# Second attention layer: residual additions of the projection output and the LayerNorm offset moved from GpSimd arithmetic to accumulating DMAs

A Trainium2 kernel in raw Bass, reviewed for correctness before it was run.

## The reference

~~~python
import numpy as np
import jax
import jax.numpy as jnp
def _softmax(x, axis=-1):
    return jax.nn.softmax(x, axis=axis)
def _gelu(x):
    return jax.nn.gelu(x, approximate=True)
def _silu(x):
    return jax.nn.silu(x)
def _sigmoid(x):
    return jax.nn.sigmoid(x)
def _layernorm(x, axis=-1, eps=1e-05):
    m = jnp.mean(x, axis=axis, keepdims=True)
    v = jnp.var(x, axis=axis, keepdims=True)
    return (x - m) / jnp.sqrt(v + eps)
def _scatter_add(tgt, idx, src, axis=0):
    return tgt.at[idx].add(src)
def _segment_sum(src, seg, n):
    return jax.ops.segment_sum(src, seg, n)
kernel_name = 'mk_adj_preln_d4_adj_r2_3ebd68'
def setup_inputs(seed: int=0):
    np.random.seed(seed)
    _w = jnp.asarray
    def _rec_inputs():
        import jax
        import jax.numpy as jnp
        _gk = jax.random.key(seed)
        x = -0.0002928 + 1 * jax.random.normal(jax.random.fold_in(_gk, 1), (128, 64, 256), jnp.float32)
        _a = jax.random.bernoulli(jax.random.fold_in(_gk, 2), 0.0625, (64, 64))
        _a = jnp.logical_or(_a, jnp.swapaxes(_a, -1, -2))
        _a = jnp.logical_or(_a, jnp.eye(64, dtype=bool))
        _af = _a.astype(jnp.float32)
        adj = _af
        return (x, adj)
    x, adj = _rec_inputs()
    def _L0_gnn_setup():
        import jax, jax.numpy as jnp
        import numpy as np
        B, N, D, H = (4, 1024, 256, 8)
        HD = D // H
        key = jax.random.key(seed)
        ks = jax.random.split(key, 10)
        x = jax.random.normal(ks[0], (B, N, D), dtype=jnp.float32)
        adj = (jax.random.uniform(ks[1], (N, N)) < 0.1).astype(jnp.float32)
        s = 1.0 / np.sqrt(D)
        Wq = jax.random.normal(ks[2], (D, D), dtype=jnp.float32) * s
        Wk = jax.random.normal(ks[3], (D, D), dtype=jnp.float32) * s
        Wv = jax.random.normal(ks[4], (D, D), dtype=jnp.float32) * s
        Wo = jax.random.normal(ks[5], (D, D), dtype=jnp.float32) * s
        bq = jnp.zeros((D,), jnp.float32)
        bk = jnp.zeros((D,), jnp.float32)
        bv = jnp.zeros((D,), jnp.float32)
        bo = jnp.zeros((D,), jnp.float32)
        return {'x': x, 'adj': adj, 'Wq': Wq, 'bq': bq, 'Wk': Wk, 'bk': bk, 'Wv': Wv, 'bv': bv, 'Wo': Wo, 'bo': bo}
    _L0_gnn_all = _L0_gnn_setup()
    _L0_gnn_in = {k: v for k, v in _L0_gnn_all.items() if k in ('Wq', 'bq', 'Wk', 'bk', 'Wv', 'bv', 'Wo', 'bo')}
    del _L0_gnn_all
    def _L1_gnn_setup():
        import jax, jax.numpy as jnp
        import numpy as np
        B, N, D, H = (16, 1025, 256, 8)
        LN_EPS = 1e-05
        def _make_mask(key, n):
            n_proto = n - 1
            adj = jax.random.bernoulli(key, 0.03, (n_proto, n_proto)).astype(jnp.float32)
            adj = jnp.clip(adj + adj.T + jnp.eye(n_proto, dtype=jnp.float32), 0.0, 1.0)
            mask = jnp.zeros((n, n), dtype=jnp.float32)
            mask = mask.at[0, :].set(1.0).at[:, 0].set(1.0)
            mask = mask.at[1:, 1:].set(adj)
            return mask
        key = jax.random.key(seed)
        ks = jax.random.split(key, 7)
        s = 1.0 / np.sqrt(D)
        return {'x': jax.random.normal(ks[0], (B, N, D), dtype=jnp.float32), 'w_qkv': jax.random.uniform(ks[1], (D, 3 * D), dtype=jnp.float32, minval=-s, maxval=s), 'w_proj': jax.random.uniform(ks[2], (D, D), dtype=jnp.float32, minval=-s, maxval=s), 'b_proj': jnp.zeros((D,), dtype=jnp.float32), 'ln_gamma': jnp.ones((D,), dtype=jnp.float32), 'ln_beta': jnp.zeros((D,), dtype=jnp.float32), 'attn_mask': _make_mask(ks[3], N)}
    _L1_gnn_all = _L1_gnn_setup()
    _L1_gnn_in = {k: v for k, v in _L1_gnn_all.items() if k in ('w_qkv', 'w_proj', 'b_proj', 'ln_gamma', 'ln_beta')}
    del _L1_gnn_all
    def _L2_gnn_setup():
        import jax, jax.numpy as jnp
        import numpy as np
        ALPHA = 0.2
        key = jax.random.key(seed)
        k0, k1, k2, k3 = jax.random.split(key, 4)
        B, N, C, F = (64, 512, 256, 256)
        x = jax.random.normal(k0, (B, N, C), dtype=jnp.float32)
        W = jax.random.normal(k1, (C, F), dtype=jnp.float32) * (1.414 / np.sqrt(C + F))
        a = jax.random.normal(k2, (2 * F, 1), dtype=jnp.float32) * (1.414 / np.sqrt(2 * F + 1))
        beta = jnp.ones((1,), dtype=jnp.float32)
        mask = (jax.random.uniform(k3, (N, N)) < 0.3).astype(jnp.float32)
        return {'x': x, 'W': W, 'a': a, 'beta': beta, 'mask': mask}
    _L2_gnn_all = _L2_gnn_setup()
    _L2_gnn_in = {k: v for k, v in _L2_gnn_all.items() if k in ('W', 'a', 'beta')}
    del _L2_gnn_all
    def _L3_gnn_setup():
        import jax, jax.numpy as jnp
        import numpy as np
        B, N, D, T = (64, 128, 256, 3)
        def _lin(v, W, b):
            return jnp.einsum('...i,oi->...o', v, W) + b
        key = jax.random.key(seed)
        ks = jax.random.split(key, 12)
        s2 = 1.0 / np.sqrt(2 * D)
        s1 = 1.0 / np.sqrt(D)
        return {'x': jax.random.normal(ks[0], (B, N, D), jnp.float32), 'in_mat': jax.random.uniform(ks[1], (N, N), jnp.float32) / N, 'out_mat': jax.random.uniform(ks[2], (N, N), jnp.float32) / N, 'w3_w': jax.random.normal(ks[3], (D, 2 * D), jnp.float32) * s2, 'w3_b': jnp.zeros((D,), jnp.float32), 'u3_w': jax.random.normal(ks[4], (D, D), jnp.float32) * s1, 'u3_b': jnp.zeros((D,), jnp.float32), 'w4_w': jax.random.normal(ks[5], (D, 2 * D), jnp.float32) * s2, 'w4_b': jnp.zeros((D,), jnp.float32), 'w5_w': jax.random.normal(ks[6], (D, 2 * D), jnp.float32) * s2, 'w5_b': jnp.zeros((D,), jnp.float32), 'u5_w': jax.random.normal(ks[7], (D, D), jnp.float32) * s1, 'u5_b': jnp.zeros((D,), jnp.float32)}
    _L3_gnn_all = _L3_gnn_setup()
    _L3_gnn_in = {k: v for k, v in _L3_gnn_all.items() if k in ('w3_w', 'w3_b', 'u3_w', 'u3_b', 'w4_w', 'w4_b', 'w5_w', 'w5_b', 'u5_w', 'u5_b')}
    del _L3_gnn_all
    return {'x': x, 'adj': adj, 'L0_gnn_Wq': _L0_gnn_in['Wq'], 'L0_gnn_bq': _L0_gnn_in['bq'], 'L0_gnn_Wk': _L0_gnn_in['Wk'], 'L0_gnn_bk': _L0_gnn_in['bk'], 'L0_gnn_Wv': _L0_gnn_in['Wv'], 'L0_gnn_bv': _L0_gnn_in['bv'], 'L0_gnn_Wo': _L0_gnn_in['Wo'], 'L0_gnn_bo': _L0_gnn_in['bo'], 'L1_gnn_w_qkv': _L1_gnn_in['w_qkv'], 'L1_gnn_w_proj': _L1_gnn_in['w_proj'], 'L1_gnn_b_proj': _L1_gnn_in['b_proj'], 'L1_gnn_ln_gamma': _L1_gnn_in['ln_gamma'], 'L1_gnn_ln_beta': _L1_gnn_in['ln_beta'], 'L2_gnn_W': _L2_gnn_in['W'], 'L2_gnn_a': _L2_gnn_in['a'], 'L2_gnn_beta': _L2_gnn_in['beta'], 'L3_gnn_w3_w': _L3_gnn_in['w3_w'], 'L3_gnn_w3_b': _L3_gnn_in['w3_b'], 'L3_gnn_u3_w': _L3_gnn_in['u3_w'], 'L3_gnn_u3_b': _L3_gnn_in['u3_b'], 'L3_gnn_w4_w': _L3_gnn_in['w4_w'], 'L3_gnn_w4_b': _L3_gnn_in['w4_b'], 'L3_gnn_w5_w': _L3_gnn_in['w5_w'], 'L3_gnn_w5_b': _L3_gnn_in['w5_b'], 'L3_gnn_u5_w': _L3_gnn_in['u5_w'], 'L3_gnn_u5_b': _L3_gnn_in['u5_b']}
def reference(x, adj, L0_gnn_Wq, L0_gnn_bq, L0_gnn_Wk, L0_gnn_bk, L0_gnn_Wv, L0_gnn_bv, L0_gnn_Wo, L0_gnn_bo, L1_gnn_w_qkv, L1_gnn_w_proj, L1_gnn_b_proj, L1_gnn_ln_gamma, L1_gnn_ln_beta, L2_gnn_W, L2_gnn_a, L2_gnn_beta, L3_gnn_w3_w, L3_gnn_w3_b, L3_gnn_u3_w, L3_gnn_u3_b, L3_gnn_w4_w, L3_gnn_w4_b, L3_gnn_w5_w, L3_gnn_w5_b, L3_gnn_u5_w, L3_gnn_u5_b):
    import jax
    import jax.numpy as jnp
    def _L0_gnn_ref(x, adj, Wq, bq, Wk, bk, Wv, bv, Wo, bo):
        import jax, jax.numpy as jnp
        import numpy as np
        B, N, D, H = (4, 1024, 256, 8)
        HD = D // H
        b, n, d = x.shape
        q = (x @ Wq + bq).reshape(b, n, H, HD)
        k = (x @ Wk + bk).reshape(b, n, H, HD)
        v = (x @ Wv + bv).reshape(b, n, H, HD)
        scores = jnp.einsum('bqhd,bkhd->bhqk', q, k) / jnp.sqrt(jnp.float32(HD))
        scores = scores + (1.0 - adj)[None, None, :, :] * -1000000000.0
        attn = jax.nn.softmax(scores, axis=-1)
        out = jnp.einsum('bhqk,bkhd->bqhd', attn, v).reshape(b, n, d)
        return out @ Wo + bo
    def _L1_gnn_ref(x, w_qkv, w_proj, b_proj, ln_gamma, ln_beta, attn_mask):
        import jax, jax.numpy as jnp
        import numpy as np
        B, N, D, H = (16, 1025, 256, 8)
        LN_EPS = 1e-05
        def _make_mask(key, n):
            n_proto = n - 1
            adj = jax.random.bernoulli(key, 0.03, (n_proto, n_proto)).astype(jnp.float32)
            adj = jnp.clip(adj + adj.T + jnp.eye(n_proto, dtype=jnp.float32), 0.0, 1.0)
            mask = jnp.zeros((n, n), dtype=jnp.float32)
            mask = mask.at[0, :].set(1.0).at[:, 0].set(1.0)
            mask = mask.at[1:, 1:].set(adj)
            return mask
        b, n, d = x.shape
        hd = d // H
        scale = hd ** (-0.5)
        qkv = (x @ w_qkv).reshape(b, n, 3, H, hd).transpose(2, 0, 3, 1, 4)
        q, k, v = (qkv[0], qkv[1], qkv[2])
        attn = jnp.einsum('bhnd,bhmd->bhnm', q, k) * scale
        attn = jnp.where(attn_mask[None, None] == 0, -jnp.inf, attn)
        attn = jax.nn.softmax(attn, axis=-1)
        o = jnp.einsum('bhnm,bhmd->bhnd', attn, v).transpose(0, 2, 1, 3).reshape(b, n, d)
        o = o @ w_proj + b_proj
        mu = jnp.mean(o, axis=-1, keepdims=True)
        var = jnp.mean(jnp.square(o - mu), axis=-1, keepdims=True)
        ln = (o - mu) * jax.lax.rsqrt(var + LN_EPS) * ln_gamma + ln_beta
        return o + ln
    def _L2_gnn_ref(x, W, a, beta, mask):
        import jax, jax.numpy as jnp
        import numpy as np
        ALPHA = 0.2
        F_ = W.shape[1]
        h = jnp.einsum('bnc,cf->bnf', x, W)
        a1, a2 = (a[:F_, 0], a[F_:, 0])
        s1 = jnp.einsum('bnf,f->bn', h, a1)
        s2 = jnp.einsum('bnf,f->bn', h, a2)
        e = jax.nn.leaky_relu(s1[:, :, None] + s2[:, None, :], negative_slope=ALPHA)
        e = e * mask[None, :, :]
        att = jax.nn.softmax(e, axis=2)
        h_prime = jnp.einsum('bij,bjf->bif', att, h)
        return jax.nn.elu(h_prime + beta * h)
    def _L3_gnn_ref(x, in_mat, out_mat, w3_w, w3_b, u3_w, u3_b, w4_w, w4_b, w5_w, w5_b, u5_w, u5_b):
        import jax, jax.numpy as jnp
        import numpy as np
        B, N, D, T = (64, 128, 256, 3)
        def _lin(v, W, b):
            return jnp.einsum('...i,oi->...o', v, W) + b
        h = x
        for _ in range(T):
            a_in = jnp.einsum('nm,bmd->bnd', in_mat, h)
            a_out = jnp.einsum('nm,bmd->bnd', out_mat, h)
            av = jnp.concatenate([a_in, a_out], axis=-1)
            z = jax.nn.sigmoid(_lin(av, w3_w, w3_b) + _lin(h, u3_w, u3_b))
            r = jax.nn.sigmoid(_lin(av, w4_w, w4_b) + _lin(h, u3_w, u3_b))
            hv = jnp.tanh(_lin(av, w5_w, w5_b) + _lin(r * h, u5_w, u5_b))
            h = (1.0 - z) * h + z * hv
        return h
    h = jnp.maximum(_layernorm(x, axis=-1), 0.0)
    x = x + _L0_gnn_ref(h, adj, L0_gnn_Wq, L0_gnn_bq, L0_gnn_Wk, L0_gnn_bk, L0_gnn_Wv, L0_gnn_bv, L0_gnn_Wo, L0_gnn_bo)
    h = jnp.maximum(_layernorm(x, axis=-1), 0.0)
    x = x + _L1_gnn_ref(h, L1_gnn_w_qkv, L1_gnn_w_proj, L1_gnn_b_proj, L1_gnn_ln_gamma, L1_gnn_ln_beta, adj)
    h = jnp.maximum(_layernorm(x, axis=-1), 0.0)
    x = x + _L2_gnn_ref(h, L2_gnn_W, L2_gnn_a, L2_gnn_beta, adj)
    h = jnp.maximum(_layernorm(x, axis=-1), 0.0)
    x = x + _L3_gnn_ref(h, adj, adj, L3_gnn_w3_w, L3_gnn_w3_b, L3_gnn_u3_w, L3_gnn_u3_b, L3_gnn_w4_w, L3_gnn_w4_b, L3_gnn_w5_w, L3_gnn_w5_b, L3_gnn_u5_w, L3_gnn_u5_b)
    return x
_drawn_inputs = setup_inputs
def setup_inputs(seed=0):
    import zlib
    import numpy as np
    out = dict(_drawn_inputs(seed))
    spreads = {'L0_gnn_bq': (0.0, 0.778),
     'L0_gnn_bk': (0.0, 0.8),
     'L0_gnn_bv': (0.0, 0.1),
     'L0_gnn_bo': (0.0, 0.1),
     'L1_gnn_b_proj': (0.0, 0.1),
     'L1_gnn_ln_gamma': (1.0, 0.2),
     'L1_gnn_ln_beta': (0.0, 0.1),
     'L3_gnn_w3_b': (0.0, 0.356),
     'L3_gnn_u3_b': (0.0, 0.447),
     'L3_gnn_w4_b': (0.0, 0.8),
     'L3_gnn_w5_b': (0.0, 0.278),
     'L3_gnn_u5_b': (0.0, 0.1)}
    factors = {'L2_gnn_a': 7.924}
    for name, (base, spread) in spreads.items():
        noise = np.random.default_rng([zlib.crc32(name.encode()), seed]).standard_normal(out[name].shape)
        drawn = base * np.exp(spread * noise) if base else spread * noise
        out[name] = jnp.asarray(drawn.astype(out[name].dtype))
    for name, factor in factors.items():
        out[name] = (out[name] * factor).astype(out[name].dtype)
    return out
~~~

## The kernel before

This version passed the check below.

Parts that the change does not touch are left out, as marked.

~~~python
import concourse.bass as bass
from concourse import mybir
from contextlib import ExitStack
import numpy as np
F32 = mybir.dt.float32
F32R = mybir.dt.float32r
ALU = mybir.AluOpType
ACT = mybir.ActivationFunctionType
AX = mybir.AxisListType
B, N, D = 128, 64, 256
HEADS = 8
HD = D // HEADS
P = 128
EPS = 1e-5
ALPHA = 0.2
TILES = B * N // P
CT = 4
CW = CT * P
CHUNKS = TILES // CT
FT = D // P
BANK = 512
STEPS = 3
MASKED = -3e38
# ... lines 24 to 30 left out
def exists(chunk):
    return not isinstance(chunk, int) or 0 <= chunk < CHUNKS
class Phase(ExitStack):
    def __init__(self, nc):
# ... lines 35 to 37 left out
    def semaphore(self, nc, name):
        self.handles.append(nc.alloc_semaphore(name))
# ... lines 40 to 45 left out
class Parts:
    def __init__(self, ctx, nc, name, shape):
        self.hi = ctx.enter_context(nc.sbuf_tensor(name + "_hi", shape, F32R))
        self.lo = ctx.enter_context(nc.sbuf_tensor(name + "_lo", shape, F32R))
# ... lines 50 to 59 left out
def spread_rows(ap, times):
    return ap.rearrange("(a n) -> a n", a=1).to_broadcast([times, ap.shape[0]])
def load_columns(ap):
    return ap.rearrange("(f p) -> p f", p=P)
def attention_phase(nc, x, ident, psum, layers, first_load):
    scores, ring = psum
    R = P // HD
    T = 2 * CHUNKS
    SCALE = float(np.float32(1.0) / np.sqrt(np.float32(HD)))
    with Phase(nc) as ctx:
        def sb(name, shape, dt=F32):
            return ctx.enter_context(nc.sbuf_tensor(f"at_{name}", shape, dt))
        def sem(name):
            return ctx.semaphore(nc, f"at_{name}")
        names = ["q", "k", "v", "o"]
        parts = [{n: Parts(ctx, nc, f"at{l}_w{n}", [P, FT, D]) for n in names} for l in range(2)]
        stage = sb("stage", [P, len(names), FT, D])
        adj2 = sb("adj2", [P, N])
        masks = [sb("mask0", [P, N]), sb("mask1", [P, N])]
        mask_step = sb("mask_step", [P, N])
        out_bias = [sb("out_bias0", [P, D]), sb("out_bias1", [P, D])]
        col_bias = sb("col_bias", [P, 3, FT])
        bv_rows = sb("bv_rows", [P, FT, P])
        gamma = sb("gamma", [P, D])
        beta = sb("beta", [P, D])
        beta_less_one = sb("beta_less_one", [P, D])
        stats = sb("stats", [P, 2 * CT, 6])
        mean_var = sb("mean_var", [P, 2 * CT, 2])
        var_eps = sb("var_eps", [P, 2 * CT])
        minus_mean = sb("minus_mean", [P, 2 * CT])
        rstd = sb("rstd", [P, 2, 2 * CT])
        shift_by = sb("shift_by", [P, 2, 2 * CT])
        minus_half = sb("minus_half", [P, 2 * CT])
        eps = sb("eps", [P, 2 * CT])
        carrier = sb("carrier", [P, 1])
        hn = sb("hn", [P, CT, D])
        hT = Parts(ctx, nc, "at_hT", [P, FT, CW])
        qT = sb("qT", [P, FT, CW])
        kT = sb("kT", [P, FT, CW])
        v = sb("v", [P, 2, CT, D])
        s = sb("s", [P, 2, R, CT, 2, N])
        mx = sb("mx", [P, R, CT * 2])
        total = sb("total", [P, R, CT * 2])
        rtotal = sb("rtotal", [P, R, CT * 2])
        pT = sb("pT", [P, R, CT, P])
        oT = Parts(ctx, nc, "at_oT", [P, FT, CW])
        o = sb("o", [P, 2, CT, D])
        o_n = sb("o_n", [P, 2, CT, D])
        w_loaded = [sem(f"w{n}_loaded") for n in names]
        w1_loaded = sem("w1_loaded")
# ... lines 110 to 121 left out
        rstd_ready = sem("rstd_ready")
        hn_ready = sem("hn_ready")
        xT_ready = sem("xT_ready")
        hT_hi_ready = sem("hT_hi_ready")
        hT_lo_ready = sem("hT_lo_ready")
        qk_ready = sem("qk_ready")
        qk_copied = sem("qk_copied")
        v_ready = sem("v_ready")
        v_copied = sem("v_copied")
        s_ready = sem("s_ready")
        s_masked = sem("s_masked")
        s_max = sem("s_max")
        s_shifted = sem("s_shifted")
        p_exp = sem("p_exp")
        p_total = sem("p_total")
        p_rtotal = sem("p_rtotal")
        p_ready = sem("p_ready")
        pT_ready = sem("pT_ready")
        pT_copied = sem("pT_copied")
        oT_ready = sem("oT_ready")
        oT_hi_ready = sem("oT_hi_ready")
        oT_lo_ready = sem("oT_lo_ready")
        out_ready = sem("out_ready")
        x_biased = sem("x_biased")
        x_done = sem("x_done")
        o_bn = sem("o_bn")
        o_stats_ready = sem("o_stats_ready")
        o_n_ready = sem("o_n_ready")
        o_scaled = sem("o_scaled")
        o_ln_ready = sem("o_ln_ready")
        x_plus_o = sem("x_plus_o")
        x_final = sem("x_final")
        X_CUTS = [0, 1, 3, CHUNKS]
        w0, w1 = layers
        small = [(adj2[0:N, :], w0["adj"]), (adj2[N:P, :], w0["adj"])]
        small += [(col_bias[:, n, :], load_columns(w0[b])) for n, b in enumerate(("bq", "bk", "bv"))]
        small += [(out_bias[0][:], spread_rows(w0["bo"], P)), (out_bias[1][:], spread_rows(w1["bo"], P))]
        small += [(gamma[:], spread_rows(w1["gamma"], P)), (beta[:], spread_rows(w1["beta"], P))]
        def exists(c):
            return not isinstance(c, int) or 0 <= c < T
        def layer_of(c, lay):
            return c // CHUNKS if isinstance(c, int) else lay
        def in_first(c, lay):
            return exists(c) and layer_of(c, lay) == 0
        def in_second(c, lay):
            return exists(c) and layer_of(c, lay) == 1
        def x_of(c, lay, t, width):
            return x[:, bass.ds((c - layer_of(c, lay) * CHUNKS) * CT + t, width), :]
        def iterations(eng, body, last):
            for i in range(-1, 3):
                body(i, i % 2, 0)
            with eng.Fori(0, (CHUNKS - 6) // 2) as j:
                body(j * 2 + 3, 1, 0)
                body(j * 2 + 4, 0, 0)
            for i in range(CHUNKS - 3, CHUNKS + 4):
                body(i, i % 2, 0)
            with eng.Fori(0, (CHUNKS - 6) // 2) as j:
                body(j * 2 + CHUNKS + 4, 0, 1)
                body(j * 2 + CHUNKS + 5, 1, 1)
            for i in range(T - 2, T + last):
                body(i, i % 2, 1)
        with nc.Block() as block:
# ... lines 184 to 200 left out
            def _(pool):
# ... lines 202 to 204 left out
                def norms(i, par, lay):
                    of_x, of_o = exists(i + 2), in_second(i - 3, lay)
                    if not (of_x or of_o):
                        return
# ... lines 209 to 212 left out
                    if of_o:
                        pool.wait_ge(o_stats_ready, i - 3 - CHUNKS + 1)
                    if exists(i):
                        wait(pool, hn_ready, i + 1)
                    pool.tensor_tensor(var_eps[:, cols], mean_var[:, cols, 1], eps[:, cols], ALU.add)\
                        .then_inc(rstd_steps, 1)
                    pool.tensor_scalar(minus_mean[:, cols], mean_var[:, cols, 0], -1.0, 1.0, ALU.mult, ALU.mult)\
                        .then_inc(rstd_steps, 1)
                    pool.wait_ge(rstd_steps, k * 3 + 2)
                    pool.tensor_tensor(rstd[:, par, cols], var_eps[:, cols], minus_half[:, cols], ALU.pow)\
                        .then_inc(rstd_steps, 1)
                    pool.wait_ge(rstd_steps, k * 3 + 3)
                    pool.tensor_tensor(shift_by[:, par, cols], minus_mean[:, cols], rstd[:, par, cols], ALU.mult)\
                        .then_inc(rstd_ready, 1)
                def shift(i, par, r):
                    pool.wait_ge(s_max, i * R + r + 1)
                    sr = s[:, par, r, :, :, :].rearrange("p t m k -> p (t m) k")
                    pool.tensor_tensor(sr, sr, mx[:, r, :].unsqueeze(2).to_broadcast([P, CT * 2, N]),
                                       ALU.subtract).then_inc(s_shifted, 1)
                def normalise(i, par, r):
                    pool.wait_ge(p_rtotal, i * R + r + 1)
                    sr = s[:, par, r, :, :, :].rearrange("p t m k -> p (t m) k")
                    pool.tensor_tensor(sr, sr, rtotal[:, r, :].unsqueeze(2).to_broadcast([P, CT * 2, N]),
                                       ALU.mult).then_inc(p_ready, 1)
                def body(i, par, lay):
                    norms(i, par, lay)
                    if exists(i):
                        shift(i, par, 0)
                        shift(i, par, 1)
                    if in_first(i - 1, lay):
                        if isinstance(i, int) and i == 1:
                            pool.wait_ge(bias_ready, 1)
                        pool.wait_ge(hn_ready, i)
                        xc = x_of(i - 1, lay, 0, CT)
                        pool.tensor_tensor(xc, xc, out_bias[0][:].unsqueeze(1).to_broadcast([P, CT, D]),
                                           ALU.add).then_inc(x_biased, 1)
                    if in_second(i - 3, lay):
                        c = i - 3
                        d = c - CHUNKS
                        op = 1 - par
                        xc = x_of(c, lay, 0, CT)
                        pool.wait_ge(x_done, c * 2 + 2)
                        pool.tensor_tensor(xc, xc, o[:, op, :, :], ALU.add).then_inc(x_plus_o, 1)
                    if exists(i):
                        shift(i, par, 2)
                        shift(i, par, 3)
                    if in_second(i - 3, lay):
                        pool.wait_ge(o_n_ready, d + 1)
                        pool.tensor_tensor(o_n[:, op, :, :], o_n[:, op, :, :],
                                           gamma[:].unsqueeze(1).to_broadcast([P, CT, D]),
                                           ALU.mult).then_inc(o_scaled, 1)
                    if exists(i):
                        for r in range(R):
                            normalise(i, par, r)
                    if in_second(i - 3, lay):
                        c = i - 3
                        d = c - CHUNKS
                        op = 1 - par
                        pool.wait_ge(o_scaled, d + 1)
                        pool.tensor_tensor(o_n[:, op, :, :], o_n[:, op, :, :],
                                           beta_less_one[:].unsqueeze(1).to_broadcast([P, CT, D]),
                                           ALU.add).then_inc(o_ln_ready, 1)
                norms(-2, 0, 0)
                iterations(pool, body, 3)
            @block.scalar
            def _(act):
                def normalise(i, par, lay):
                    act.wait_ge(rstd_ready, i + 3)
                    if exists(i + 1):
                        wait(act, xT_ready, (i + 2) * FT)
                    for t in range(CT):
                        last = act.activation(hn[:, t:t + 1, :], x_of(i + 2, lay, t, 1), ACT.Relu,
                                              bias=shift_by[:, par, t:t + 1], scale=rstd[:, par, t:t + 1])
                    last.then_inc(hn_ready, 1)
                def split_high(c):
                    for f in range(FT):
                        act.wait_ge(xT_ready, c * FT + f + 1)
                        act.activation(hT.hi[:, f, :], ring[:, f, :], ACT.Copy).then_inc(hT_hi_ready, 1)
                def copy_projection(c, n, dst, lay):
                    for m in range(FT):
                        act.wait_ge(qk_ready, c * 2 * FT + n * FT + m + 1)
                        bank = ring[:, (2 + m) if n == 0 else m, :]
                        if layer_of(c, lay) == 0:
                            ins = act.activation(dst[:, m, :], bank, ACT.Identity, bias=col_bias[:, n, m:m + 1])
                        else:
                            ins = act.activation(dst[:, m, :], bank, ACT.Copy)
# ... lines 299 to 308 left out
                def body(i, par, lay):
# ... lines 310 to 314 left out
                    if exists(i + 1):
                        split_high(i + 1)
                    if in_second(i - 3, lay):
                        d = i - 3 - CHUNKS
                        op = 1 - par
                        act.wait_ge(rstd_ready, i + 3)
                        if in_second(i - 5, lay) and not exists(i + 2):
                            act.wait_ge(x_final, d - 1)
                        for t in range(CT):
                            last = act.activation(o_n[:, op, t, :], o[:, op, t, :], ACT.Identity,
                                                  bias=shift_by[:, par, CT + t:CT + t + 1],
                                                  scale=rstd[:, par, CT + t:CT + t + 1])
# ... lines 327 to 348 left out
                    if isinstance(i, int) and i == -1:
                        act.wait_ge(w_loaded[3], 16)
                        act.activation(parts[0]["o"].hi[:], stage[:, 3, :, :], ACT.Copy).then_inc(w_hi_ready, 1)
                        act.activation(bv_rows[:], col_bias[:, 2, :].unsqueeze(2).to_broadcast([P, FT, P]), ACT.Copy)\
                            .then_inc(bv_spread, 1)
                    if isinstance(i, int) and i == CHUNKS - 3:
                        act.wait_ge(w1_loaded, 16 * len(names))
                        for n in range(len(names)):
# ... lines 357 to 365 left out
            def _(dve):
# ... lines 367 to 369 left out
                def x_stats(c, lay):
                    if isinstance(c, int) and c in X_CUTS[:3]:
                        dve.wait_ge(x_loaded[X_CUTS.index(c)], 16)
                    if layer_of(c, lay) == 1:
                        dve.wait_ge(x_done, (c - CHUNKS) * 2 + 2)
                    for t in range(CT):
                        last = dve.bn_stats(stats[:, t, :], x_of(c, lay, t, 1))
                    last.then_inc(bn_done, 1)
                    wait(dve, rstd_ready, c)
# ... lines 379 to 398 left out
                def mask_and_max(i, par, r, lay):
                    dve.wait_ge(s_ready, i + 1)
                    dve.scalar_tensor_tensor(
                        sr(par, r), scores[:, r, :].rearrange("p (a k) -> p a k", k=N), SCALE,
                        masks[layer_of(i, lay)][:].unsqueeze(1).to_broadcast([P, CT * 2, N]),
                        ALU.mult, ALU.add).then_inc(s_masked, 1)
                    dve.wait_ge(s_masked, i * R + r + 1)
                    dve.reduce_max(mx[:, r, :], sr(par, r), AX.X).then_inc(s_max, 1)
# ... lines 407 to 411 left out
                def take_out(c, g, op, lay):
                    dve.wait_ge(out_ready, c * 2 + g + 1)
                    ob = ring[:, 2 + g, :].rearrange("p (t c) -> p t c", t=2)
                    if layer_of(c, lay) == 0:
                        xc = x_of(c, lay, 2 * g, 2)
                        dve.tensor_tensor(xc, xc, ob, ALU.add).then_inc(x_done, 1)
                    else:
                        dve.tensor_tensor(o[:, op, 2 * g:2 * g + 2, :], ob,
                                          out_bias[1][:].unsqueeze(1).to_broadcast([P, 2, D]),
                                          ALU.add).then_inc(x_done, 1)
                def body(i, par, lay):
                    if exists(i + 2):
                        x_stats(i + 2, lay)
                    if exists(i):
                        mask_and_max(i, par, 0, lay)
                        mask_and_max(i, par, 1, lay)
                    if exists(i + 1):
                        for f in range(FT):
                            dve.wait_ge(hT_hi_ready, (i + 1) * FT + f + 1)
                            dve.tensor_tensor(hT.lo[:, f, :], ring[:, f, :], f32(hT.hi[:, f, :]),
                                              ALU.subtract).then_inc(hT_lo_ready, 1)
                    if exists(i):
                        mask_and_max(i, par, 2, lay)
                    if exists(i - 2):
                        c = i - 2
                        if layer_of(c, lay) == 0:
                            dve.wait_ge(x_biased, c + 1)
                        elif in_second(i - 4, lay):
                            dve.wait_ge(x_plus_o, i - 4 - CHUNKS + 1)
                            dve.wait_ge(o_n_ready, i - 4 - CHUNKS + 1)
                        take_out(c, 0, par, lay)
                    if exists(i):
                        mask_and_max(i, par, 3, lay)
                    if exists(i - 2):
                        take_out(i - 2, 1, par, lay)
                    if exists(i - 1):
                        c = i - 1
                        for g in range(2):
                            dve.wait_ge(oT_hi_ready, c * 2 + g + 1)
                            dve.tensor_tensor(
                                oT.lo[:].rearrange("p m (t g q) -> p g t m q", t=CT, g=2)[:, g],
                                ring[:, g, :].rearrange("p (t m q) -> p t m q", t=CT, m=FT),
                                f32(oT.hi[:]).rearrange("p m (t g q) -> p g t m q", t=CT, g=2)[:, g],
                                ALU.subtract).then_inc(oT_lo_ready, 1)
                    if exists(i):
                        for r in range(R):
                            sums(i, par, r)
                    if in_second(i - 2, lay):
                        c = i - 2
                        dve.wait_ge(x_done, c * 2 + 2)
                        o_norm_stats(c, c - CHUNKS, par)
                    if in_second(i - 4, lay):
                        c = i - 4
                        dve.wait_ge(o_ln_ready, c - CHUNKS + 1)
                        dve.wait_ge(x_plus_o, c - CHUNKS + 1)
                        xc = x_of(c, lay, 0, CT)
                        dve.tensor_tensor(xc, xc, o_n[:, par, :, :], ALU.add).then_inc(x_final, 1)
                    if isinstance(i, int) and i == 0:
                        dve.wait_ge(bias_product, 1)
                        dve.tensor_tensor(out_bias[0][:], out_bias[0][:], scores[:, 0, 0:D], ALU.add)\
                            .then_inc(bias_ready, 1)
                    if isinstance(i, int) and i == CHUNKS - 3:
                        split_low(1, range(len(names)))
                    if isinstance(i, int) and i == -1:
                        dve.wait_ge(small_loaded, 16 * len(small))
                        dve.tensor_scalar(mask_step[:], adj2[:], -1.0, 1.0, ALU.mult, ALU.add).then_inc(mask_steps, 1)
                        dve.tensor_scalar(masks[1][:], adj2[:], 0.0, MASKED, ALU.is_equal, ALU.mult)\
                            .then_inc(mask_steps, 1)
                        dve.tensor_scalar(beta_less_one[:], beta[:], 1.0, -1.0, ALU.mult, ALU.add)
                        dve.wait_ge(mask_steps, 2)
                        dve.tensor_scalar(masks[0][:], mask_step[:], -1e9, None, ALU.mult).then_inc(mask_steps, 1)
                        split_low(0, [3])
                        dve.wait_ge(mask_steps, 3)
                x_stats(0, 0)
                split_low(0, range(3))
                iterations(dve, body, 4)
            @block.tensor
            def _(pe):
                def columns(parts_, m):
                    return [pair(parts_, slice(None), k, slice(m * P, (m + 1) * P)) for k in range(FT)]
                hT_moving = [pair(hT, slice(None), k, slice(None)) for k in range(FT)]
                def scores_of(i):
                    for t in range(CT):
                        for g in range(2):
                            tok = slice(t * P + g * N, t * P + (g + 1) * N)
                            for m in range(2):
                                for r in range(R):
                                    rows = slice(r * HD, (r + 1) * HD)
                                    last = pe.matmul(
                                        scores[m * N:(m + 1) * N, r, (2 * t + g) * N:(2 * t + g + 1) * N],
                                        qT[rows, m, tok], kT[rows, m, tok], start=True, stop=True)
                    last.then_inc(s_ready, 1)
                def rows_product(stationary, weight, bank, g, signal, hT_split=None):
# ... lines 505 to 511 left out
                def body(i, par, lay):
# ... lines 513 to 534 left out
                    if exists(i + 1):
                        for f in range(FT):
                            if exists(i - 1):
                                pe.wait_ge(pT_copied, (i - 1) * R + f + 1)
                            pe.wait_ge(hn_ready, i + 2)
                            for t in range(CT):
                                last = pe.transpose(ring[:, f, t * P:(t + 1) * P], hn[:, t, f * P:(f + 1) * P], ident[:])
# ... lines 542 to 570 left out
                    if exists(i + 1):
                        c = i + 1
                        own = parts[layer_of(c, lay)]
                        for n, name in enumerate(("q", "k")):
                            if isinstance(i, int) and i == -1:
                                pe.wait_ge(w_lo_ready, n + 1)
                            if isinstance(c, int) and c == CHUNKS and n == 0:
                                pe.wait_ge(w_lo_ready, 2 * len(names))
                            if n == 0:
# ... lines 580 to 603 left out
def graph_attention_phase(nc, x, ident, psum, a, next_weights):
    wide, ring = psum
    WX = D + 2
    with Phase(nc) as ctx:
        def sb(name, shape, dt=F32):
            return ctx.enter_context(nc.sbuf_tensor(f"l2_{name}", shape, dt))
        def sem(name):
            return ctx.semaphore(nc, f"l2_{name}")
# ... lines 612 to 627 left out
        adj2 = sb("adj2", [P, N])
        beta = sb("beta", [P, 1])
        hw = sb("hw", [P, 2, CT, WX])
        e = sb("e", [P, CT, N])
# ... lines 632 to 669 left out
        rstd_ready = sem("rstd_ready")
        hn_ready = sem("hn_ready")
        xT_ready = sem("xT_ready")
        hT_hi_ready = sem("hT_hi_ready")
        hT_lo_ready = sem("hT_lo_ready")
        BEGIN = 3
        def iterations(eng, body):
            for i in range(-1, BEGIN):
                body(i, i % 2)
            with eng.Fori(0, (CHUNKS - 3 - BEGIN) // 2) as j:
                body(j * 2 + BEGIN, 1)
                body(j * 2 + BEGIN + 1, 0)
            for i in range(CHUNKS - 3, CHUNKS + 1):
                body(i, i % 2)
        with nc.Block() as block:
            @block.sync
            def _(sp):
# ... lines 687 to 690 left out
                for g in range(2):
                    sp.dma_start(adj2[g * N:(g + 1) * N, :], a["adj"]).then_inc(small_loaded, 16)
                sp.dma_start(beta[:], spread_rows(a["L2_gnn_beta"], P)).then_inc(small_loaded, 16)
                next_weights.load(sp)
            @block.gpsimd
            def _(pool):
# ... lines 697 to 700 left out
                def norm(c, q):
                    pool.wait_ge(stats_ready, c + 1)
                    wait(pool, hn_ready, c - 1)
                    pool.tensor_tensor(var_eps[:], mean_var[:, :, 1], eps[:], ALU.add).then_inc(rstd_steps, 1)
                    pool.tensor_scalar(minus_mean[:], mean_var[:, :, 0], -1.0, 1.0, ALU.mult, ALU.mult)\
                        .then_inc(rstd_steps, 1)
                    pool.wait_ge(rstd_steps, c * 3 + 2)
                    pool.tensor_tensor(rstd[:, q, :], var_eps[:], minus_half[:], ALU.pow).then_inc(rstd_steps, 1)
                    pool.wait_ge(rstd_steps, c * 3 + 3)
                    pool.tensor_tensor(shift_by[:, q, :], minus_mean[:], rstd[:, q, :], ALU.mult)\
                        .then_inc(rstd_ready, 1)
                def body(i, par):
                    if exists(i):
                        pool.wait_ge(e_max, i + 1)
                        pool.tensor_tensor(e[:], e[:], mx[:].unsqueeze(2).to_broadcast([P, CT, N]),
                                           ALU.subtract).then_inc(e_shifted, 1)
                    if exists(i + 3):
# ... lines 718 to 722 left out
            def _(act):
                def normalise(c, q):
                    act.wait_ge(rstd_ready, c + 1)
                    wait(act, xT_ready, c * FT)
                    for t in range(CT):
                        last = act.activation(hn[:, t:t + 1, :], x[:, bass.ds(c * CT + t, 1), :], ACT.Relu,
                                              bias=shift_by[:, q, t:t + 1], scale=rstd[:, q, t:t + 1])
                    last.then_inc(hn_ready, 1)
                normalise(0, 0)
                act.wait_ge(wa_steps, 2)
                act.activation(w.hi[:], w_ext[:], ACT.Copy).then_inc(w_hi_ready, 1)
                act.activation(wa2.hi[:], w_ext[:, :, D + 1:D + 2].to_broadcast([P, FT, P]), ACT.Copy)\
                    .then_inc(w_hi_ready, 1)
                def body(i, par):
# ... lines 737 to 761 left out
            def _(dve):
# ... lines 763 to 787 left out
                dve.tensor_tensor(wa2.lo[:], w_ext[:, :, D + 1:D + 2].to_broadcast([P, FT, P]), f32(wa2.hi[:]),
                                  ALU.subtract).then_inc(w_lo_ready, 1)
                dve.tensor_scalar(beta_ident[:], ident[:], beta[:, 0:1], None, ALU.mult).then_inc(beta_ident_ready, 1)
                dve.wait_ge(beta_ident_ready, 1)
                x_stats(1)
                def body(i, par):
                    if exists(i):
# ... lines 795 to 802 left out
                        dve.wait_ge(e_sum, i + 1)
                        dve.scalar_tensor_tensor(e_lrelu[:], e[:], ALPHA, e[:], ALU.mult, ALU.max).then_inc(e_leaky, 1)
                        dve.wait_ge(e_leaky, i + 1)
                        dve.tensor_tensor(e[:], e_lrelu[:], adj2[:].unsqueeze(1).to_broadcast([P, CT, N]), ALU.mult)\
# ... lines 807 to 814 left out
                    if exists(i - 1):
                        c = i - 1
                        for g in range(2):
                            dve.wait_ge(y_read, c * 2 + g + 1)
                            y = wide[:, 2 + g, 0:2 * D].rearrange("p (t c) -> p t c", t=2)
                            xc = x[:, bass.ds(c * CT + 2 * g, 2), :]
                            dve.scalar_tensor_tensor(xc, y, 0.0, xc, ALU.max, ALU.add).then_inc(x_plus_pos, 1)
                    if exists(i):
                        dve.wait_ge(e_exp, i + 1)
# ... lines 824 to 841 left out
                    if exists(i - 1):
# ... lines 843 to 845 left out
                        xc = x[:, bass.ds(c * CT, CT), :]
                        dve.tensor_tensor(xc, xc, y_neg[:], ALU.add).then_inc(x_done, 1)
                iterations(dve, body)
            @block.tensor
            def _(pe):
                hT_moving = [pair(hT, slice(None), k, slice(None)) for k in range(FT)]
                def transpose_x(c):
                    pe.wait_ge(hn_ready, c + 1)
                    for f in range(FT):
                        for t in range(CT):
# ... lines 856 to 893 left out
class RecurrenceWeights:
    def __init__(self, nc, ctx, a):
        self.w = ctx.enter_context(nc.sbuf_tensor("l3_w_stage", [P, 3, FT, 2 * D], F32))
        self.u = ctx.enter_context(nc.sbuf_tensor("l3_u_stage", [P, 2, FT, D], F32))
        self.b = ctx.enter_context(nc.sbuf_tensor("l3_b_stage", [P, 5, FT], F32))
        self.w_loaded = ctx.enter_context(nc.semaphore("l3_w_loaded"))
        self.b_loaded = ctx.enter_context(nc.semaphore("l3_b_loaded"))
# ... lines 901 to 910 left out
def recurrence_phase(nc, x, ident, psum, a, weights, out):
    bank_a, bank_b = psum
    ring, high = bank_b, bank_a
    GROUPS = CHUNKS // 2
    HALVES = 2 * STEPS
    with Phase(nc) as ctx:
        def sb(name, shape, dt=F32):
            return ctx.enter_context(nc.sbuf_tensor(f"l3_{name}", shape, dt))
        def sem(name):
            return ctx.semaphore(nc, f"l3_{name}")
# ... lines 921 to 1028 left out
        with nc.Block() as block:
            @block.sync
            def _(sp):
# ... lines 1032 to 1036 left out
                with sp.Fori(0, CHUNKS) as c:
                    sp.wait_ge(x_done, c * 2 + 2)
                    sp.dma_start(dst[:, bass.ds(c * CT, CT), :], x[:, bass.ds(c * CT, CT), :]).then_inc(stored, 16)
                sp.wait_ge(stored, 16 * CHUNKS)
            @block.gpsimd
            def _(pool):
# ... lines 1043 to 1046 left out
                def norm(c):
                    pool.wait_ge(stats_ready, c + 1)
                    wait(pool, hn_ready, c)
                    pool.tensor_tensor(var_eps[:], mean_var[:, :, 1], eps[:], ALU.add).then_inc(rstd_steps, 1)
                    pool.tensor_scalar(minus_mean[:], mean_var[:, :, 0], -1.0, 1.0, ALU.mult, ALU.mult)\
                        .then_inc(rstd_steps, 1)
                    pool.wait_ge(rstd_steps, c * 3 + 2)
                    pool.tensor_tensor(rstd[:], var_eps[:], minus_half[:], ALU.pow).then_inc(rstd_steps, 1)
                    pool.wait_ge(rstd_steps, c * 3 + 3)
                    pool.tensor_tensor(shift_by[:], minus_mean[:], rstd[:], ALU.mult).then_inc(rstd_ready, 1)
                norm(0)
                with pool.Fori(1, CHUNKS) as c:
                    norm(c)
            @block.scalar
            def _(act):
# ... lines 1062 to 1067 left out
                def normalise(c, q):
                    act.wait_ge(rstd_ready, c + 1)
                    for t in range(CT):
                        last = act.activation(hn[q][:, t:t + 1, :], x[:, bass.ds(c * CT + t, 1), :], ACT.Relu,
                                              bias=shift_by[:, t:t + 1], scale=rstd[:, t:t + 1])
                    last.then_inc(hn_ready, 1)
                def enter(c, me):
                    for f in range(FT):
# ... lines 1076 to 1132 left out
            def _(dve):
# ... lines 1134 to 1148 left out
                for n, (wb, ub) in enumerate(((0, 3), (1, 3), (2, 4))):
                    dve.tensor_tensor(bias[:, n, :], b_stage[:, wb, :], b_stage[:, ub, :], ALU.add).then_inc(b_ready, 1)
                for n, m in enumerate(mats):
                    dve.wait_ge(wT_hi_ready, n + 1)
# ... lines 1153 to 1160 left out
                def leave(c):
                    for q in range(2):
                        dve.wait_ge(final_ready, c * 2 + q + 1)
                        xc = x[:, bass.ds(c * CT + 2 * q, 2), :]
                        dve.tensor_tensor(xc, xc, ring[:, 2 + q, :].rearrange("p (t d) -> p t d", t=2),
                                          ALU.add).then_inc(x_done, 1)
                def body(s):
                    n = s.n
# ... lines 1169 to 1171 left out
                    if not s.first:
                        dve.wait_ge(r_done, n * FT)
                        dve.tensor_tensor(rh[:], r[:], old[:], ALU.mult).then_inc(rh_done, 1)
                        dve.wait_ge(rh_hi_ready, n)
                        dve.tensor_tensor(rhp.lo[:], rh[:], f32(rhp.hi[:]), ALU.subtract).then_inc(rh_lo_ready, 1)
# ... lines 1177 to 1185 left out
                    if not s.first:
                        dve.wait_ge(z_done, n * FT)
                        for m in range(FT):
# ... lines 1189 to 1191 left out
                            dve.wait_ge(hv_minus_h, (n - 1) * FT + m + 1)
                            dve.tensor_tensor(hv[:, m, :], hv[:, m, :], z[:, m, :], ALU.mult).then_inc(hv_gated, 1)
                            dve.wait_ge(hv_gated, (n - 1) * FT + m + 1)
                            dve.tensor_tensor(new[:, m, :], old[:, m, :], hv[:, m, :], ALU.add).then_inc(h_done, 1)
                    if not s.last:
                        dve.wait_ge(hu_copied, (n + 1) * FT)
                        for m in range(FT):
                            dve.wait_ge(r_ready, n * FT + m + 1)
                            dve.tensor_tensor(r[:, m, :], ring[:, m, :], hu[:, m, :], ALU.add).then_inc(r_added, 1)
                    if s.enters is not None:
                        enter(s.enters, s.other)
# ... lines 1203 to 1207 left out
                    if not s.last:
                        for m in range(FT):
                            dve.wait_ge(z_ready, n * FT + m + 1)
                            dve.tensor_tensor(z[:, m, :], high[:, m, :], hu[:, m, :], ALU.add).then_inc(z_added, 1)
                    if s.k == 0 and s.leaves is not None:
                        leave(s.leaves)
# ... lines 1214 to 1217 left out
            def _(pe):
# ... lines 1219 to 1222 left out
                def enter(c, q):
                    pe.wait_ge(hn_ready, c + 1)
                    for f in range(FT):
                        for t in range(CT):
# ... lines 1227 to 1311 left out
def build(nc, a, out):
    with ExitStack() as ctx:
        x = ctx.enter_context(nc.sbuf_tensor("x", [P, TILES, D], F32))
        ident = ctx.enter_context(nc.sbuf_tensor("ident", [P, P], F32))
        scores = ctx.enter_context(nc.psum_tensor("scores", [P, 4, BANK], F32))
        ring = ctx.enter_context(nc.psum_tensor("ring", [P, 4, BANK], F32))
        ident_steps = ctx.enter_context(nc.semaphore("ident_steps"))
# ... lines 1319 to 1341 left out
INPUTS = ["x", "adj", "L0_gnn_Wq", "L0_gnn_bq", "L0_gnn_Wk", "L0_gnn_bk", "L0_gnn_Wv", "L0_gnn_bv",
# ... lines 1343 to 1346 left out
def kernel(**inputs):
# ... lines 1348 to 1353 left out
    for name in INPUTS:
        v = np.ascontiguousarray(inputs[name])
        arrays[f"in_{name}"] = v
        handles[name] = nc.dram_tensor(f"in_{name}", v.shape, mb.dt.from_np(v.dtype), kind="ExternalInput").ap()
    out = nc.dram_tensor("out_x", (B, N, D), mb.dt.float32, kind="ExternalOutput").ap()
# ... lines 1359 to 1362 left out
~~~

## The change

The change takes two full-width elementwise additions per chunk off the GpSimd engine in the second attention layer. The offset `beta_less_one`, widened to `[P, CT, D]`, is added to the residual `x` by an accumulating DMA as soon as the chunk has been normalised. The projection output `o` is added by a second accumulating DMA once it has been copied out of PSUM. GpSimd then keeps only the gamma product, and VectorE adds the scaled LayerNorm term last.

~~~diff
--- before.py
+++ after.py
@@ -81,9 +81,9 @@
         col_bias = sb("col_bias", [P, 3, FT])
         bv_rows = sb("bv_rows", [P, FT, P])
         gamma = sb("gamma", [P, D])
         beta = sb("beta", [P, D])
-        beta_less_one = sb("beta_less_one", [P, D])
+        beta_less_one = sb("beta_less_one", [P, CT, D])
         stats = sb("stats", [P, 2 * CT, 6])
         mean_var = sb("mean_var", [P, 2 * CT, 2])
         var_eps = sb("var_eps", [P, 2 * CT])
         minus_mean = sb("minus_mean", [P, 2 * CT])
@@ -147,9 +147,9 @@
         o_bn = sem("o_bn")
         o_stats_ready = sem("o_stats_ready")
         o_n_ready = sem("o_n_ready")
         o_scaled = sem("o_scaled")
-        o_ln_ready = sem("o_ln_ready")
+        x_plus_beta = sem("x_plus_beta")
         x_plus_o = sem("x_plus_o")
         x_final = sem("x_final")
         X_CUTS = [0, 1, 3, CHUNKS]
         w0, w1 = layers
@@ -245,15 +245,19 @@
                         pool.wait_ge(hn_ready, i)
                         xc = x_of(i - 1, lay, 0, CT)
                         pool.tensor_tensor(xc, xc, out_bias[0][:].unsqueeze(1).to_broadcast([P, CT, D]),
                                            ALU.add).then_inc(x_biased, 1)
+                    if in_second(i - 1, lay):
+                        pool.wait_ge(hn_ready, i)
+                        pool.dma_start(x_of(i - 1, lay, 0, CT), beta_less_one[:], accum_op=ALU.add)\
+                            .then_inc(x_plus_beta, 16)
                     if in_second(i - 3, lay):
                         c = i - 3
                         d = c - CHUNKS
                         op = 1 - par
-                        xc = x_of(c, lay, 0, CT)
                         pool.wait_ge(x_done, c * 2 + 2)
-                        pool.tensor_tensor(xc, xc, o[:, op, :, :], ALU.add).then_inc(x_plus_o, 1)
+                        pool.wait_ge(x_plus_beta, 16 * (d + 1))
+                        pool.dma_start(x_of(c, lay, 0, CT), o[:, op, :, :], accum_op=ALU.add).then_inc(x_plus_o, 16)
                     if exists(i):
                         shift(i, par, 2)
                         shift(i, par, 3)
                     if in_second(i - 3, lay):
@@ -263,16 +267,8 @@
                                            ALU.mult).then_inc(o_scaled, 1)
                     if exists(i):
                         for r in range(R):
                             normalise(i, par, r)
-                    if in_second(i - 3, lay):
-                        c = i - 3
-                        d = c - CHUNKS
-                        op = 1 - par
-                        pool.wait_ge(o_scaled, d + 1)
-                        pool.tensor_tensor(o_n[:, op, :, :], o_n[:, op, :, :],
-                                           beta_less_one[:].unsqueeze(1).to_broadcast([P, CT, D]),
-                                           ALU.add).then_inc(o_ln_ready, 1)
                 norms(-2, 0, 0)
                 iterations(pool, body, 3)
             @block.scalar
             def _(act):
@@ -436,9 +432,9 @@
                         c = i - 2
                         if layer_of(c, lay) == 0:
                             dve.wait_ge(x_biased, c + 1)
                         elif in_second(i - 4, lay):
-                            dve.wait_ge(x_plus_o, i - 4 - CHUNKS + 1)
+                            dve.wait_ge(x_plus_o, 16 * (i - 4 - CHUNKS + 1))
                             dve.wait_ge(o_n_ready, i - 4 - CHUNKS + 1)
                         take_out(c, 0, par, lay)
                     if exists(i):
                         mask_and_max(i, par, 3, lay)
@@ -461,10 +457,10 @@
                         dve.wait_ge(x_done, c * 2 + 2)
                         o_norm_stats(c, c - CHUNKS, par)
                     if in_second(i - 4, lay):
                         c = i - 4
-                        dve.wait_ge(o_ln_ready, c - CHUNKS + 1)
-                        dve.wait_ge(x_plus_o, c - CHUNKS + 1)
+                        dve.wait_ge(o_scaled, c - CHUNKS + 1)
+                        dve.wait_ge(x_plus_o, 16 * (c - CHUNKS + 1))
                         xc = x_of(c, lay, 0, CT)
                         dve.tensor_tensor(xc, xc, o_n[:, par, :, :], ALU.add).then_inc(x_final, 1)
                     if isinstance(i, int) and i == 0:
                         dve.wait_ge(bias_product, 1)
@@ -476,9 +472,10 @@
                         dve.wait_ge(small_loaded, 16 * len(small))
                         dve.tensor_scalar(mask_step[:], adj2[:], -1.0, 1.0, ALU.mult, ALU.add).then_inc(mask_steps, 1)
                         dve.tensor_scalar(masks[1][:], adj2[:], 0.0, MASKED, ALU.is_equal, ALU.mult)\
                             .then_inc(mask_steps, 1)
-                        dve.tensor_scalar(beta_less_one[:], beta[:], 1.0, -1.0, ALU.mult, ALU.add)
+                        dve.tensor_scalar(beta_less_one[:], beta[:].unsqueeze(1).to_broadcast([P, CT, D]), 1.0, -1.0,
+                                          ALU.mult, ALU.add)
                         dve.wait_ge(mask_steps, 2)
                         dve.tensor_scalar(masks[0][:], mask_step[:], -1e9, None, ALU.mult).then_inc(mask_steps, 1)
                         split_low(0, [3])
                         dve.wait_ge(mask_steps, 3)
~~~

## The check

The check is the build for the chip, then a run in the instruction-level simulator with its race detector on. The run must end, and the outputs must be finite and agree with the reference within bounds. The ways it can end:

A. it passes
B. a data race: two accesses to the same memory (SBUF, PSUM or DRAM) that nothing orders, a PSUM bank conflict among them
C. a semaphore race: a wait that different increments can meet, or an increment or clear that is not ordered with a wait and can change what the wait sees
D. deadlock or hang: instructions wait on each other for ever, whether the build finds the cycle, the simulator stops, or the run times out
E. NaN or inf turns up in an output or on the way
F. wrong values: finite, but they differ from the reference by more than the check allows
G. a read of memory that was never written or still holds another tile's data, or an access out of bounds
H. the build refuses the kernel: no space, an operand or instruction that the hardware rules do not allow, or a check of the builder such as low-precision accumulation
I. the chip stops the program with an error

## The review, before the run

**DMA semaphores (highest risk).** `x_plus_beta` and `x_plus_o` are each shared by sixteen DMAs, one per chunk of the second layer. Both are waited on at running multiples of 16.

Take GpSimd at trip i = CHUNKS+3 = 19.
- The offset DMA for chunk 16 was issued at trip 17 and the one for chunk 17 at trip 18.
- The one for chunk 18 is issued in this trip, just above the wait.
- Then comes `pool.wait_ge(x_plus_beta, 16 * (d + 1))` with d = 0, so the wait is for 16.

No wait on `x_plus_beta` precedes this one, so three DMAs may be in flight. They can add 48 in total, and the wait asks for 16. Sixteen can be made of part of each DMA, or of a later one alone.

The Trainium skill (DMA: Bandwidth & Descriptors) says that the engines of one DMA finish independently. It also says that two DMAs in flight on one semaphore can satisfy an earlier wait before the earlier data has landed. The same queue gives no completion order that ties a count of 16 to the first DMA. The o-DMA that follows reads and rewrites the same bytes of `x`, so this wait is the only thing separating two read-modify-writes.

In steady state three are always outstanding: at trip i, chunks i-3, i-2 and i-1. Only the last wait, for 256, equals everything issued.

`x_plus_o` has the same form. VectorE at trip c+4 waits for `16 * (i - 4 - CHUNKS + 1)`. By then GpSimd at its own trip c+4 may already have issued the o-DMA of chunk c+1. That issue needs `s_max`, `x_done` and `x_plus_beta`, but nothing about the o-DMA of chunk c. This wait guards both the reuse of `o[:, op]` in `take_out` and the final add into `x`.

The unchanged code avoids this pattern where it is visible. `x_loaded` has one semaphore per cut and `w_loaded` one per weight. `small_loaded`, `w1_loaded` and `stored` are waited on at their totals.

**First access to x.** The offset DMA writes chunk i-1 after `pool.wait_ge(hn_ready, i)`. That count means chunk i-1 has been normalised, so ScalarE has read it. VectorE's statistics come earlier in the same chain. Layer 0 writes are covered by `x_done`, which `x_stats` waits on. Safe.

**`beta_less_one`.** VectorE writes it at trip -1 with no increment. GpSimd has since waited on many later VectorE increments through `s_max`, and the earlier version relied on the same chain. Safe.

**`o` and `o_n`.** `x_done >= c*2+2` precedes the o-DMA. Slot parity is consistent: `1 - par` at c+3 equals `par` at c+4. `o_scaled` at d+1 properly replaces `o_ln_ready`, since the gamma product is now GpSimd's last write to `o_n`.

**Trip coverage.** GpSimd runs to T+2, so offset DMAs cover chunks 16 to 31 and o-DMAs do too. VectorE runs to T+3 and waits for the last `x_plus_o` value, 256. No increment is missing, so a hang is unlikely.

**Space.** The wider tile adds 3 KiB per partition. The visible attention tensors with `x` and `ident` come to about 191.4 KiB. Adding the 16 KiB of recurrence weights, if they are live too, gives about 207.4 KiB against roughly 208 usable. It fits, though tightly.

**Operand rules.** Accumulating DMA is issued from GpSimd, which the skill requires. Both sides are fp32, with 128 partitions and a contiguous 4 KiB per partition. `16 * (d + 1)` puts the integer to the left of a loop expression, a small build risk.

**Numerics.** The sum is only reassociated. The -1 is still added once and nothing reads `x` in between. Safe.

**Least trusted place:** `pool.wait_ge(x_plus_beta, 16 * (d + 1))`, directly after another DMA on the same semaphore. If the simulator treats one queue's completions as ordered, the version passes.

Chances: A 25%, B 8%, C 58%, D 2%, E 1%, F 1%, G 1%, H 3%, I 1%.

Forecast: C

## The result

The version failed with a semaphore race.

~~~text
SemaphoreRace: Pool (I-483) waits for semaphore $149 at_x_plus_beta >= 16, which can be met by Pool (I-427) (incremented it to 16) and also by Pool (I-480) (incremented it to 48): on hardware the wait may pass after either.
~~~

## The repair

A later version passed the same check. Against the failing version:

~~~diff
--- before.py
+++ after.py
@@ -242,26 +242,31 @@
                     if in_first(i - 1, lay):
                         if isinstance(i, int) and i == 1:
                             pool.wait_ge(bias_ready, 1)
                         pool.wait_ge(hn_ready, i)
                         xc = x_of(i - 1, lay, 0, CT)
                         pool.tensor_tensor(xc, xc, out_bias[0][:].unsqueeze(1).to_broadcast([P, CT, D]),
                                            ALU.add).then_inc(x_biased, 1)
                     if in_second(i - 1, lay):
                         pool.wait_ge(hn_ready, i)
+                        if in_second(i - 2, lay):
+                            pool.wait_ge(x_plus_beta, 16 * (i - 1 - CHUNKS))
                         pool.dma_start(x_of(i - 1, lay, 0, CT), beta_less_one[:], accum_op=ALU.add)\
                             .then_inc(x_plus_beta, 16)
                     if in_second(i - 3, lay):
                         c = i - 3
                         d = c - CHUNKS
                         op = 1 - par
                         pool.wait_ge(x_done, c * 2 + 2)
-                        pool.wait_ge(x_plus_beta, 16 * (d + 1))
+                        if not exists(i - 1):
+                            pool.wait_ge(x_plus_beta, 16 * CHUNKS)
+                        if in_second(i - 4, lay):
+                            pool.wait_ge(x_plus_o, 16 * d)
                         pool.dma_start(x_of(c, lay, 0, CT), o[:, op, :, :], accum_op=ALU.add).then_inc(x_plus_o, 16)
                     if exists(i):
                         shift(i, par, 2)
                         shift(i, par, 3)
                     if in_second(i - 3, lay):
                         pool.wait_ge(o_n_ready, d + 1)
                         pool.tensor_tensor(o_n[:, op, :, :], o_n[:, op, :, :],
                                            gamma[:].unsqueeze(1).to_broadcast([P, CT, D]),
                                            ALU.mult).then_inc(o_scaled, 1)
~~~

## Which parts matter

Each of these was run through the same check:

- only the part of the repair at lines 251 to 251 (from `pool.dma_start(x_of(i - 1, lay, 0, CT), beta_less_one[:], accum_op=ALU`) of the failing version: failed with a semaphore race ("SemaphoreRace: DVE (I-2847) waits for semaphore $150 at_x_plus_o >= 16, which can be met by Pool (I-485) (incremented it to 16) and also by Pool (I-577) (incremented it to 32): on hardware the wait may pass after either.")
- only the part of the repair at lines 258 to 258 (from `pool.wait_ge(x_plus_beta, 16 * (d + 1))`) of the failing version: failed with a data race ("RaceCondition: Single-core race (core 0) / READ(x) without proper synchronization with prior op WRITE(x) that updates at_x_plus_beta to 16, but this READ only waited on at_x_plus_beta >= 0. Both are SDMA packets (numbered per (queue, engine) ring, over the whole run, in the order their producers registered them): prior is packets on SWDGE queue 0 (qPoolDynamic) engines 0,1,2,3,4,5,6,7,8,9,10,11,12,13,14,15 (#0 on engine 0); current is packets on SWDGE queue 0 (qPoolDynamic) engines 0,1,2,3,4,5,6,7,8,9,10,11,12,13,14,15 (#3 on engine 0): same ring (engine")

## Why

**The fault.** Sixteen offset DMAs, one per chunk of the second layer, add 16 each to one semaphore: `.then_inc(x_plus_beta, 16)`. In the failing version GpSimd waits on it only later, before the o-DMA: `pool.wait_ge(x_plus_beta, 16 * (d + 1))`. Nothing keeps a second or third offset DMA from starting before the first is known to be complete.

With CHUNKS = 16, the guard `in_second(i - 1, lay)` is first true at trip 17.
- Trip 17 issues the offset DMA of chunk 16, which raises the count to 16. The tool calls it I-427.
- Trip 18 issues the one for chunk 17, which makes 32 if it comes second.
- Trip 19 issues the one for chunk 18, which makes 48. The tool calls it I-480.
- Further down trip 19, `in_second(i - 3, lay)` is true for the first time with d = 0, and the wait asks for 16. This is I-483.

GpSimd has not waited on `x_plus_beta` before that point, so up to 48 increments may be pending against a wait for 16. The message says just this: the wait "can be met by Pool (I-427)" and "also by Pool (I-480)". So passing it does not show that chunk 16's offset has landed. The o-DMA that follows reads and rewrites the same bytes of `x`.

**A second fault of the same form.** `x_plus_o` is also shared by sixteen DMAs. VectorE waits for `16 * (i - 4 - CHUNKS + 1)` while GpSimd may already have issued the next chunk's o-DMA. The first message does not mention this. The run of line 251 alone shows it: VectorE's wait for 16 can be met by I-485 (to 16) and by I-577 (to 32).

**The repair.**
- Line 251 adds `pool.wait_ge(x_plus_beta, 16 * (i - 1 - CHUNKS))` before each offset DMA but the first. That value is everything issued so far: 16 at trip 18, 32 at trip 19, 240 at trip 32. Only one offset DMA is then in flight, and each value has one way to be reached. With this part alone the `x_plus_beta` message no longer appears and the `x_plus_o` race is reported instead.
- In line 258, `pool.wait_ge(x_plus_o, 16 * d)` does the same for the o-DMAs. The next one starts only when all earlier ones have landed, so VectorE's waits have one meaning. VectorE's lines did not need to change.
- Line 258 also drops the old per-chunk wait. Line 251 now covers it: at trip i it waits for every chunk up to i-2, and the o-DMA is for chunk i-3. At trips 33 and 34 no offset DMA is issued, so `pool.wait_ge(x_plus_beta, 16 * CHUNKS)` takes its place.

Neither part suffices alone. Line 258 without line 251 leaves the o-DMA's read of `x` unordered after the offset DMA's write. The tool reports a data race with `x_plus_beta >= 0`, although both DMAs use the same queue and engines.

This is a cure and not a way to quiet the check, because each wait on these two semaphores can now be met only after the DMA it stands for has landed.

The wider `beta_less_one`, the switch from `o_ln_ready` to `o_scaled` and the moved additions are unchanged between the failing and the passing version, so they are not the fault.

**Not settled.** It was not run whether keeping the old `16 * (d + 1)` wait beside line 251 and the `x_plus_o` wait would also pass. By the arithmetic above it would be redundant until trip 34, where it asks for 256. A semaphore per in-flight DMA was not run either.

## On a chip

Yes, it could do harm. The Trainium skill (DMA: Bandwidth & Descriptors) says that early increments of a later DMA can satisfy a wait meant for an earlier one, with stale data seen on trn2, and that a write landing in the middle of an accumulating DMA on the same bytes is lost, so elements of `x` could silently miss an addend. How often this would happen here is not shown; the offset DMAs are issued two trips ahead, and no chip run is printed.

## The review in hindsight

The review was right, and the trace of trip 19 decided it. It noted that the DMA for chunk 18 is "issued in this trip, just above the wait" and that "No wait on `x_plus_beta` precedes this one". From these it derived 48 pending increments against a wait for 16, the numbers in the tool's message.

It also found that "`x_plus_o` has the same form" and listed what the next o-DMA depends on, "nothing about the o-DMA of chunk c" among it. The run of line 251 alone confirmed that.

Its remaining doubt, that the simulator might treat one queue's completions as ordered, was refuted by the first message.

One phrase is too strong: "three are always outstanding". Earlier ones may already have landed; what the waits leave open is at most 48 pending increments when the wait is reached, and these may be spread over more than three DMAs.

## What to carry to other kernels

When engine arithmetic is turned into DMAs that share one counting semaphore, compare each wait value with the total that may have been issued by then. If more may have been issued than the wait asks for, and the later DMAs were not held back until the count had reached that value, the wait does not identify its DMA, even on a single queue. Two cures are to wait for all earlier DMAs before issuing the next, as the repair does, or to give each DMA in flight its own semaphore, as the skill page advises; waiting at the total, as for `small_loaded`, `w1_loaded` and `stored`, is another. Check every semaphore that the DMAs of the change increment: here fixing the first race uncovered the same one on the second.
